# A change to a kernel

A Trainium2 kernel in raw Bass. Each change is traced through the code before it is run; then its result is given, and at the end why.

## The inputs

From the reference program:

~~~python
kernel_name = 'mk_pixart_resid_d4_seqx_r8_2682c3'
~~~

The reference program's inputs, by name, type and shape:

~~~text
x: float32 [2, 512, 128]
ctx_1024: float32 [2, 77, 128]
cond_1024: float32 [2, 128]
mask_BxS_bf0: bool [2, 512]
mask_BxS2_bf0: bool [2, 77]
L0_xcond_W_att: float32 [256, 128]
L0_xcond_V_att: float32 [128, 1]
L0_xcond_Wi: float32 [256, 384]
L0_xcond_Uh: float32 [128, 384]
L0_xcond_b: float32 [384]
L0_ffn_ws1: float32 [128, 128]
L0_ffn_bs1: float32 [128]
L0_ffn_ws2: float32 [128, 128]
L0_ffn_bs2: float32 [128]
L0_ffn_We1: float32 [31, 128, 128]
L0_ffn_Be1: float32 [31, 128]
L0_ffn_We2: float32 [31, 128, 128]
L0_ffn_Be2: float32 [31, 128]
L0_ffn_Wr: float32 [128, 31]
L0_ffn_br: float32 [31]
L1_xcond_n1_w: float32 [6, 256, 128]
L1_xcond_n1_b: float32 [6, 256]
L1_xcond_n2_w: float32 [6, 256, 128]
L1_xcond_n2_b: float32 [6, 256]
L1_xcond_n3_w: float32 [6, 256, 128]
L1_xcond_n3_b: float32 [6, 256]
L1_xcond_qkv_w: float32 [6, 384, 128]
L1_xcond_so_w: float32 [6, 128, 128]
L1_xcond_cq_w: float32 [6, 128, 128]
L1_xcond_ck_w: float32 [6, 128, 128]
L1_xcond_cv_w: float32 [6, 128, 128]
L1_xcond_co_w: float32 [6, 128, 128]
L1_xcond_f1_w: float32 [6, 512, 128]
L1_xcond_f1_b: float32 [6, 512]
L1_xcond_f2_w: float32 [6, 128, 512]
L1_xcond_f2_b: float32 [6, 128]
L1_ffn_w1: float32 [512, 128]
L1_ffn_b1: float32 [512]
L1_ffn_w2: float32 [128, 512]
L1_ffn_b2: float32 [128]
L2_xcond_q_mu: float32 [1, 1, 128]
L2_xcond_q_logsig: float32 [1, 1, 128]
L2_xcond_lnkv_g: float32 [128]
L2_xcond_lnkv_b: float32 [128]
L2_xcond_lnq_g: float32 [128]
L2_xcond_lnq_b: float32 [128]
L2_xcond_lnm_g: float32 [128]
L2_xcond_lnm_b: float32 [128]
L2_xcond_lnp_g: float32 [128]
L2_xcond_lnp_b: float32 [128]
L2_xcond_wk: float32 [128, 128]
L2_xcond_bk: float32 [128]
L2_xcond_wv: float32 [128, 128]
L2_xcond_bv: float32 [128]
L2_xcond_wq: float32 [128, 128]
L2_xcond_bq: float32 [128]
L2_xcond_wu: float32 [128, 128]
L2_xcond_bu: float32 [128]
L2_xcond_w1: float32 [128, 128]
L2_xcond_b1: float32 [128]
L2_xcond_w2: float32 [128, 128]
L2_xcond_b2: float32 [128]
L2_ffn_gate_w: float32 [128, 64]
L2_ffn_shared_gate_w: float32 [128, 1]
L2_ffn_shared_gate_up_w: float32 [128, 512]
L2_ffn_shared_down_w: float32 [256, 128]
L2_ffn_expert_gate_up_w: float32 [64, 128, 128]
L2_ffn_expert_down_w: float32 [64, 64, 128]
L3_xcond_attn1_wq: float32 [128, 1024]
L3_xcond_attn1_wk: float32 [128, 1024]
L3_xcond_attn1_wv: float32 [128, 1024]
L3_xcond_attn1_wo: float32 [1024, 128]
L3_xcond_attn1_bo: float32 [128]
L3_xcond_attn2_wq: float32 [128, 1024]
L3_xcond_attn2_wk: float32 [128, 1024]
L3_xcond_attn2_wv: float32 [128, 1024]
L3_xcond_attn2_wo: float32 [1024, 128]
L3_xcond_attn2_bo: float32 [128]
L3_xcond_ff_w1: float32 [128, 1024]
L3_xcond_ff_b1: float32 [1024]
L3_xcond_ff_w2: float32 [512, 128]
L3_xcond_ff_b2: float32 [128]
L3_xcond_norm1_w: float32 [128, 256]
L3_xcond_norm1_b: float32 [256]
L3_xcond_norm2_w: float32 [128, 256]
L3_xcond_norm2_b: float32 [256]
L3_xcond_norm3_w: float32 [128, 256]
L3_xcond_norm3_b: float32 [256]
L3_ffn_gate_w: float32 [8, 128]
L3_ffn_gate_b: float32 [8]
L3_ffn_w1: float32 [8, 128, 512]
L3_ffn_b1: float32 [8, 512]
L3_ffn_w2: float32 [8, 512, 128]
L3_ffn_b2: float32 [8, 128]
~~~

## The kernel

This version passes the check below. Parts that the changes do not touch are left out, as marked.

~~~python
import math
from collections import namedtuple
from contextlib import ExitStack, contextmanager
import numpy as np
import concourse.bass as bass
from concourse import mybir
F32 = mybir.dt.float32
BF16 = mybir.dt.bfloat16
U8 = mybir.dt.uint8
ALU = mybir.AluOpType
ACT = mybir.ActivationFunctionType
AX = mybir.AxisListType
P = 128
B, T, D = 2, 512, 128
NT = B * T // P
TPB = T // P
S = 77
# ... lines 18 to 34 left out
def offsets(layout):
    out, at = {}, 0
# ... lines 37 to 40 left out
def part(tile, layout, name):
    at, n = offsets(layout)[0][name]
    return tile[:, at:at + n]
@contextmanager
def stage(nc, names):
    with ExitStack() as ctx:
        sems = namedtuple("Semaphores", names)(*[ctx.enter_context(nc.semaphore(nc.get_next_instruction_name() + n))
                                                 for n in names.split()])
        with nc.Block() as block:
            yield block, sems
        for sem in sems:
            nc.gpsimd.sem_clear(sem)
        nc.all_engine_barrier()
class Shared:
    pass
def sbuf(ctx, nc, name, shape, dt=F32):
    return ctx.enter_context(nc.sbuf_tensor(nc.get_next_instruction_name() + name, shape, dt))
def layer_norm(nc, k, src, outT, scale=None, shift=None, keep=None):
# ... lines 59 to 119 left out
def recurrence(nc, k, small, nT, hist):
# ... lines 121 to 123 left out
    with ExitStack() as ctx:
# ... lines 125 to 131 left out
        h, total, inv, rh, tr, tz, hh, z, zc, zh, m = (v2[n] for n in "h total inv rh tr tz hh z zc zh m".split())
        rec, pre = v3["rec"], v3["pre"]
        att, sco, rec_r, rec_zh = (k.ps[:, n, :] for n in range(4))
        R, Z, H = 1, 0, 2
# ... lines 136 to 155 left out
        with stage(nc, "m_ready zh_ready h_ready h_saved att_in tanh_done scores exp_done recr_ps reczh_ps "
# ... lines 157 to 159 left out
            def _(e):
# ... lines 161 to 163 left out
                with e.Fori(0, T, GSTEP) as t:
                    for u in range(GSTEP):
# ... lines 166 to 172 left out
                        e.matmul(rec_zh[:, B:2 * B], uh[:, H * P:(H + 1) * P], h[:], start=False, stop=True,
                                 skip_group_check=True).then_inc(s.reczh_ps, 1)
# ... lines 175 to 200 left out
            def _(e):
# ... lines 202 to 204 left out
                with e.Fori(0, T, GSTEP) as t:
                    for u in range(GSTEP):
# ... lines 207 to 235 left out
                        e.tensor_tensor(zh[:], z[:], h[:], ALU.mult).then_inc(s.zh_ready, 1)
                        e.wait_ge(s.zc_done, n)
                        e.wait_ge(s.hh_done, n)
                        e.tensor_tensor(m[:], hh[:], zc[:], ALU.mult).then_inc(s.m_ready, 1)
# ... lines 240 to 242 left out
                        e.tensor_tensor(h[:], m[:], zh[:], ALU.add).then_inc(s.h_ready, 1)
# ... lines 244 to 251 left out
def router(nc, k, nT, wr, E, top, gates, bias=None, normed=False, capacity=None, gate_col=None):
    W = wr.shape[1]
    with ExitStack() as ctx:
# ... lines 255 to 260 left out
        wide = lambda v: v.unsqueeze(2).to_broadcast([P, NT, E])
# ... lines 262 to 264 left out
        with stage(nc, "logits step exps counts") as (block, s):
            @block.tensor
            def _(e):
# ... lines 268 to 271 left out
                if capacity is not None:
                    e.wait_ge(s.step, n_mask)
                    for i in range(NT):
                        for j in range(i + 1):
                            mm = e.matmul(psp[:, i // TPB, i % TPB, :], k.tri if j == i else k.ones, mask[:, j, :],
                                          start=(i % TPB == 0 and j == 0), stop=(j == i), skip_group_check=True)
# ... lines 278 to 283 left out
            def _(e):
                done = [0]
                def link(ins):
                    done[0] += 1
                    ins.then_inc(s.step, 1)
# ... lines 289 to 291 left out
                if bias is not None:
                    for b in range(B):
                        link(e.tensor_tensor(lgb[:, b], psl[:, b], bias.unsqueeze(1).to_broadcast([P, TPB, W]), ALU.add))
# ... lines 295 to 297 left out
                link(e.tensor_reduce(red[:, 0, :], lg[:, :, 0:E], AX.X, ALU.max))
                if gate_col is not None:
                    e.tensor_scalar(lg[:, :, E:W], lg[:, :, E:W], -1.0, None, ALU.mult)
                link(e.tensor_tensor(lg[:, :, 0:E], lg[:, :, 0:E], wide(red[:, 0, :]), ALU.subtract))
                e.wait_ge(s.exps, 1)
                link(e.tensor_reduce(red[:, 1, :], lg[:, :, 0:E], AX.X, ALU.add))
                link(e.reciprocal(red[:, 2, :], red[:, 1, :]))
                link(e.tensor_tensor(pr[:], lg[:, :, 0:E], wide(red[:, 2, :]), ALU.mult))
# ... lines 306 to 308 left out
                link(e.tensor_tensor(gates[:, 0:NT, 0:E], pr[:], mask[:], ALU.mult))
                if normed:
                    link(e.tensor_reduce(red[:, 3, :], best[:, :, 0:top], AX.X, ALU.add))
                    link(e.reciprocal(red[:, 0, :], red[:, 3, :]))
                    link(e.tensor_tensor(gates[:, 0:NT, 0:E], gates[:, 0:NT, 0:E], wide(red[:, 0, :]), ALU.mult))
                if capacity is not None:
# ... lines 315 to 318 left out
                    link(e.tensor_tensor(gates[:, 0:NT, 0:E], gates[:, 0:NT, 0:E], keep[:], ALU.mult))
                if gate_col is not None:
                    link(e.tensor_scalar(lg[:, :, E:W], lg[:, :, E:W], 1.0, None, ALU.add))
# ... lines 322 to 326 left out
def experts(nc, k, nT, acc, gates, blocks, b2x, func):
    with ExitStack() as ctx:
# ... lines 329 to 334 left out
        with stage(nc, "turned gt biased summed up act down " + " ".join(f"load{u}" for u in range(EU))) as (block, s):
# ... lines 336 to 346 left out
            def _(e):
                for i in range(NT):
                    e.transpose(tile(down[0], i)[0:NE, :], gates[:, i, 0:NE], k.ident).then_inc(s.turned, 1)
                e.wait_ge(s.gt, 2)
                for i in range(NT):
                    mm = e.matmul(tile(down[1], i), gT[:, i * P:(i + 1) * P], b2x, start=(i % TPB == 0), stop=True,
                                  skip_group_check=True)
                mm.then_inc(s.biased, 1)
                with e.Fori(0, NE // EU) as turn:
                    n = turn * EU
                    for u in range(EU):
# ... lines 358 to 362 left out
                        if v == 1:
                            for x in (u - 1, u):
                                for b in range(B):
                                    e.wait_ge(s.act, 2 * n + 2 * x + b + 1)
                                    e.wait_ge(s.summed, 8 * n + (8 * x + 4 * b - 4 if x else 4 * b + 1))
                                    for i in range(TPB * b, TPB * (b + 1)):
                                        mm = e.matmul(tile(down[x % 2], i), hid[x % 2][:, i * P:(i + 1) * P],
                                                      w[x][:, P:2 * P], start=(i % TPB == 0), stop=True, skip_group_check=True)
                                    mm.then_inc(s.down, 1)
            @block.scalar
            def _(e):
                for b in range(B):
                    e.wait_ge(s.turned, TPB * (b + 1))
                    e.activation(gT[:, b * T:(b + 1) * T], down[0][0:NE, b, :], ACT.Copy).then_inc(s.gt, 1)
# ... lines 377 to 385 left out
            def _(e):
                e.wait_ge(s.biased, 1)
                for i in range(NT):
                    e.tensor_tensor(acc[:, i, :], acc[:, i, :], tile(down[1], i), ALU.add).then_inc(s.summed, 1)
                with e.Fori(0, NE // EU) as turn:
                    n = turn * EU
                    for u in range(EU):
                        for i in range(NT):
                            if i % TPB == 0:
                                e.wait_ge(s.down, 2 * n + 2 * u + i // TPB + 1)
                            e.wait_ge(s.summed, 8 * n + 8 * u + i + 1)
                            e.scalar_tensor_tensor(acc[:, i, :], tile(down[u % 2], i), gates[:, i, bass.ds(n + u, 1)],
                                                   acc[:, i, :], ALU.mult, ALU.add).then_inc(s.summed, 1)
NPAIR = 34
def gated_experts(nc, k, nT, acc, gates, blocks):
    with ExitStack() as ctx:
# ... lines 402 to 408 left out
        with stage(nc, "load0 load1 gate up act hidden down summed") as (block, s):
# ... lines 410 to 419 left out
            def _(e):
                with e.Fori(0, NPAIR // 2) as turn:
                    for u in range(2):
# ... lines 423 to 427 left out
                        for b in range(B):
                            e.wait_ge(s.hidden, 4 * turn + 2 * u + b + 1)
                            e.wait_ge(s.summed, 32 * turn + 16 * u + 8 * b + 8)
                            for i in range(TPB * b, TPB * (b + 1)):
                                for x in range(2):
                                    mm = e.matmul(tile(down[x], i), hid[u][64 * x:64 * x + 64, i * P:(i + 1) * P],
                                                  w[u][64 * x:64 * x + 64, 2 * P:3 * P], start=(i % TPB == 0), stop=True,
                                                  skip_group_check=True)
# ... lines 436 to 444 left out
            def _(e):
                for i in range(16):
                    e.memset(lead[:, i:i + 1], 0.0).then_inc(s.summed, 1)
                with e.Fori(0, NPAIR // 2) as turn:
                    for u in range(2):
                        for b in range(B):
                            e.wait_ge(s.act, 4 * turn + 2 * u + b + 1)
                            e.wait_ge(s.up, 4 * turn + 2 * u + b + 1)
                            e.tensor_tensor(hid[u][:, b * T:(b + 1) * T], sil[:, b * T:(b + 1) * T], up[:, b, :],
                                            ALU.mult).then_inc(s.hidden, 1)
                        for b in range(B):
                            e.wait_ge(s.down, 4 * turn + 2 * u + b + 1)
                            for x in range(2):
                                for i in range(TPB * b, TPB * (b + 1)):
                                    e.wait_ge(s.summed, 32 * turn + 16 * u + 8 * b + 4 * x + i % TPB + (13 if x else 5))
                                    e.scalar_tensor_tensor(acc[:, i, :], tile(down[x], i),
                                                           gates[:, i, bass.ds(turn * 4 + (2 * u + x), 1)],
                                                           acc[:, i, :], ALU.mult, ALU.add).then_inc(s.summed, 1)
HG = 4
NH = 16
# ... lines 465 to 469 left out
ROWS_ALL = 66
def rotate(e, dst, x_ps, xs_ps, cos, sin, tmp, step, base):
    e.tensor_tensor(tmp, xs_ps, sin, ALU.mult).then_inc(step, 1)
    e.tensor_tensor(dst, x_ps, cos, ALU.mult).then_inc(step, 1)
    e.wait_ge(step, base + 2)
    return e.tensor_tensor(dst, dst, tmp, ALU.add)
def project_rotated(nc, k, jobs, vjob, parts_dram):
    with ExitStack() as ctx:
# ... lines 478 to 482 left out
        with stage(nc, "made rots rotated rounded rest last stored0 stored1 sent vmade vkept") as (block, s):
            @block.tensor
            def _(e):
                for n, (_, w, ws, src, c, m) in enumerate(todo):
# ... lines 487 to 489 left out
                    e.matmul(k.ps[:, 2 * (n % 2) + 1, 0:m], ws, src[:, c:c + m], start=True, stop=True).then_inc(s.made, 1)
# ... lines 491 to 495 left out
            def _(e):
                for n, (j, _, _, _, c, m) in enumerate(todo):
                    e.wait_ge(s.made, n + 1)
                    if n >= 2:
                        e.wait_ge(s.rotated, n - 1)
                    rotate(e, flat[j][:, c:c + m], k.ps[:, 2 * (n % 2), 0:m], k.ps[:, 2 * (n % 2) + 1, 0:m],
                           k.cos[:, 0:m], k.sin[:, 0:m], tmp[:, n % 2, 0:m], s.rots, 2 * n).then_inc(s.rotated, 1)
            @block.scalar
            def _(e):
                for n, (j, _, _, _, c, m) in enumerate(todo):
                    e.wait_ge(s.rotated, n + 1)
                    e.activation(part3[j][:, 0, c:c + m], flat[j][:, c:c + m], ACT.Copy).then_inc(s.rounded, 1)
                    e.wait_ge(s.rest, n + 1)
                    e.activation(part3[j][:, 1, c:c + m], flat[j][:, c:c + m], ACT.Copy).then_inc(s.rounded, 1)
                for n, (_, rows, dst) in enumerate(vparts):
                    e.wait_ge(s.vmade, n + 1)
                    e.activation(dst, k.ps[0:rows, 4 + n % 4, 0:P].rearrange("p (h c) -> p h c", c=8),
                                 ACT.Copy).then_inc(s.vkept, 1)
            @block.gpsimd
            def _(e):
                for n, (j, _, _, _, c, m) in enumerate(todo):
                    e.wait_ge(s.rounded, 2 * n + 1)
                    e.tensor_tensor(flat[j][:, c:c + m], flat[j][:, c:c + m], part3[j][:, 0, c:c + m],
                                    ALU.subtract).then_inc(s.rest, 1)
                    e.wait_ge(s.rounded, 2 * n + 2)
                    e.wait_ge(s.rest, n + 1)
                    e.tensor_tensor(part3[j][:, 2, c:c + m], flat[j][:, c:c + m], part3[j][:, 1, c:c + m],
                                    ALU.subtract).then_inc(s.last, 1)
            @block.sync
            def _(e):
                ends = 0
                for n, (_, _, _, cols, dst, order) in enumerate(jobs):
                    ends += len(cols)
                    m = sum(x for _, x in cols)
                    e.wait_ge(s.last, ends)
                    e.wait_ge(s.rounded, 2 * ends)
                    e.dma_start(parts_dram[n, :, :, 0:m].rearrange("r p t -> p r t"), part3[n][:, :, 0:m]).then_inc((s.stored0, s.stored1)[n], 16)
                for n, (_, _, _, cols, dst, order) in enumerate(jobs):
                    m = sum(x for _, x in cols)
                    e.wait_ge((s.stored0, s.stored1)[n], 16)
                    for r, which in enumerate(order):
# ... lines 537 to 543 stand in the diff
    NK = sum(n for _, n, _ in keys[0])
# ... lines 545 to 555 stand in the diff
                    b, g = units[m]
                    k0 = keys[b][0][0]
                    for j in range(4):
                        h = 4 * g + j
                        at = TPB * per * m + per * i + (j if per == 4 else 0)
                        if at >= 2 and (per == 4 or j == 0):
                            e.wait_ge(s.mred, at - 1)
                        c = 0 if per == 4 else j * NK
                        mm = e.matmul(k.ps[:, at % 2, c:c + NK], qS[0:ROWS_QK, h, b * T + i * P:b * T + (i + 1) * P],
                                      kS[0:ROWS_QK, h, k0:k0 + NK], start=(per == 4 or j == 0), stop=True,
                                      skip_group_check=True)
                        if per == 4 or j == 3:
                            mm.then_inc(s.mps, 1)
                def turn_max(m):
                    e.wait_ge(s.split, m + 1)
# ... lines 571 to 577 stand in the diff
                    n, x = steps[t]
                    b, g = units[n]
                    _, cnt, vi = keys[b][x]
                    e.wait_ge(s.prob, 2 * t + 2)
                    if n and x == 0:
                        e.wait_ge(s.kept, n)
                    for j in range(4):
# ... lines 585 to 598 stand in the diff
                            e.wait_ge(s.prob, 2 * t - 1 + p)
                        for j in (2 * p, 2 * p + 1):
                            mm = e.matmul(k.ps[0:cnt, 2 + j, :], kS[0:ROWS_ALL, 4 * g + j, k0:k0 + cnt],
# ... lines 602 to 628 stand in the diff
                    for p in range(2):
                        e.wait_ge(s.sc, 2 * t + p + 1)
                        if t >= 2:
                            e.wait_ge(s.av, t - 1)
                        e.activation(prob[0:cnt, t % 2, 2 * p:2 * p + 2, :], k.ps[0:cnt, 2 + 2 * p:4 + 2 * p, :], ACT.Exp,
# ... lines 634 to 676 stand in the diff
                    for g in range(HG):
                        mm = e.matmul(k.ps[:, b, :], k.gather[:, g * P:(g + 1) * P], out[:, g, b * T:(b + 1) * T],
                                      start=(g == 0), stop=(g == HG - 1))
# ... lines 680 to 689 stand in the diff
                    e.wait_ge(s.sums, b + 1)
                    e.reciprocal(inv[:, b, :], k.ps[:, b, :]).then_inc(s.inv, 1)
# ... lines 692 to 698 stand in the diff
        @block.tensor
        def _(e):
            for i in range(NT):
                for c in range(n_c):
                    mm = e.matmul(k.ps[:, i // TPB, (i % TPB) * P:(i % TPB + 1) * P], src[c][:, i * P:(i + 1) * P], w[c],
                                  start=(i % TPB == 0 and c == 0), stop=(c == n_c - 1), skip_group_check=True)
                if i % TPB == TPB - 1:
                    mm.then_inc(s.made, 1)
        @block.vector
        def _(e):
            for b in range(B):
                a = acc[:, TPB * b:TPB * (b + 1), :]
                e.wait_ge(s.made, b + 1)
                e.tensor_tensor(a, a, k.ps[:, b, :].rearrange("p (i d) -> p i d", d=D), ALU.add).then_inc(s.summed, 1)
            if rows is not None:
                for b in range(B):
                    a = acc[:, TPB * b:TPB * (b + 1), :]
                    e.wait_ge(s.summed, b + 1)
                    e.tensor_tensor(a, a, rows.unsqueeze(1).to_broadcast([P, TPB, D]), ALU.add).then_inc(s.summed, 1)
def hidden_layer(nc, k, w, bias, nT, out, func):
    units = [(c, b) for c in range(len(w)) for b in range(B)]
    with stage(nc, "made kept") as (block, s):
        @block.tensor
        def _(e):
            for n, (c, b) in enumerate(units):
                if n >= 8:
                    e.wait_ge(s.kept, n - 7)
                e.matmul(k.ps[:, n % 8, :], w[c], nT[:, b * T:(b + 1) * T], start=True, stop=True).then_inc(s.made, 1)
        @block.scalar
        def _(e):
            for n, (c, b) in enumerate(units):
                e.wait_ge(s.made, n + 1)
                e.activation(out[c][:, b * T:(b + 1) * T], k.ps[:, n % 8, :], func, bias=bias[c]).then_inc(s.kept, 1)
def transformer(nc, k, small, z, ctxT, layers, masks, rows, sel_dram):
    with ExitStack() as ctx:
# ... lines 734 to 736 left out
        qS = sbuf(ctx, nc, "qS", [ROWS_ALL, NH, B * T], BF16)
        kS = sbuf(ctx, nc, "kS", [ROWS_ALL, NH, B * T], BF16)
        cS = sbuf(ctx, nc, "cS", [ROWS_ALL, NH, B * S], BF16)
        V = sbuf(ctx, nc, "V", [P, NT, 16, 32])
        mrow = sbuf(ctx, nc, "mrow", [1, B * (T + S)], BF16)
        m8 = sbuf(ctx, nc, "m8", [1, B * (T + S)], U8)
        f2b = sbuf(ctx, nc, "f2b", [P, D])
        sel = sbuf(ctx, nc, "sel", [P, 2 * HG * P])
        identb = sbuf(ctx, nc, "identb", [P, P], BF16)
        k.gather, k.widen, k.identb = sel[:, 0:HG * P], sel[:, HG * P:], identb[:]
        parts_dram = nc.dram_tensor("parts", (2, 3, P, B * T), BF16).ap()
        max_dram = nc.dram_tensor("maxima", (B * HG, 8, T), BF16).ap()
        nT = k.nT
        W = lambda n: part(w, LAYER, n)
        with stage(nc, "load filled zeroed ones bias sent") as (block, s):
            @block.sync
            def _(e):
# ... lines 754 to 758 left out
                for h in range(NH):
                    e.dma_start(kS[ROW_MASK:ROW_MASK + 1, h, :], mrow[:, 0:B * T]).then_inc(s.sent, 16)
                    e.dma_start(cS[ROW_MASK:ROW_MASK + 1, h, :], mrow[:, B * T:]).then_inc(s.sent, 16)
                e.wait_ge(s.load, 48)
                e.wait_ge(s.sent, 16 * 2 * NH)
            @block.gpsimd
            def _(e):
                e.memset(V[:], 0.0).then_inc(s.zeroed, 1)
                e.wait_ge(s.zeroed, 1)
                e.memset(V[:, :, :, 8:9], 1.0).then_inc(s.ones, 1)
            @block.scalar
            def _(e):
                e.activation(identb[:], k.ident, ACT.Copy).then_inc(s.ones, 1)
            @block.vector
            def _(e):
                e.memset(qS[32:ROWS_QK], 1.0).then_inc(s.filled, 1)
                e.memset(kS[32:ROWS_QK], 0.0).then_inc(s.filled, 1)
                e.memset(cS[32:ROWS_QK], 0.0).then_inc(s.filled, 1)
                e.memset(kS[ROW_MAX:ROWS_ALL], 1.0).then_inc(s.filled, 1)
                e.memset(cS[ROW_MAX:ROWS_ALL], 1.0).then_inc(s.filled, 1)
                e.wait_ge(s.load, 48)
                e.tensor_scalar(mrow[:], m8[:], -1e30, None, ALU.mult).then_inc(s.bias, 1)
        tok = [(b * T, T) for b in range(B)]
        cols = [(b * S, S) for b in range(B)]
        vtok = [(nT[:, i * P:(i + 1) * P], P, V[:, i, :, 0:8]) for i in range(NT)]
        vctx = [(ctxT[:, b * S:(b + 1) * S], S, V[0:S, b, :, 0:8]) for b in range(B)]
        keys = [[(b * T + i * P, P, TPB * b + i) for i in range(TPB)] for b in range(B)]
        ckeys = [[(b * S, S, b)] for b in range(B)]
        lo = lambda n, c: (W(n)[:, c * P:(c + 1) * P])
        inv_sqrt = 1.0 / math.sqrt(8.0)
        with nc.Fori(0, 6) as layer:
            with stage(nc, "load") as (block, s):
                @block.sync
                def _(e):
                    e.dma_start(w[:], layers[layer]).then_inc(s.load, 16)
                    e.dma_start(f2b[:], rows[layer].to_broadcast([P, D])).then_inc(s.load, 16)
                    e.wait_ge(s.load, 32)
            modulation(nc, k, [W("n1"), W("n2"), W("n3")], [W("nb1"), W("nb2"), W("nb3")], mod)
            col = lambda n, c: [mod[:, n, c, b:b + 1] for b in range(B)]
            layer_norm(nc, k, z, nT, col(0, 0), col(0, 1))
            project_rotated(nc, k, [(W("k"), W("ks"), nT, tok, kS, K_PARTS), (W("q"), W("qs"), nT, tok, qS, Q_PARTS)],
# ... lines 800 to 816 stand in the diff
                hidden_layer(nc, k, [lo("f1", c) for c in range(4)], [W("f1b")[:, c:c + 1] for c in range(4)], nT,
                             [hid[:, c, :] for c in range(4)], ACT.Gelu)
                project_out(nc, k, [lo("f2", c) for c in range(4)], [hid[:, c, :] for c in range(4)], z, f2b[:])
def add_stream(nc, x, z):
    with stage(nc, "added") as (block, s):
        @block.vector
        def _(e):
            e.tensor_tensor(x[:], x[:], z[:], ALU.add).then_inc(s.added, 1)
ROUND = 12582912.0
F1 = 512
def quantized_net(nc, k, x, w1T, w2T, rows):
    b1, b2 = part(rows, ROWS, "f_b1"), part(rows, ROWS, "f_b2")
    with ExitStack() as ctx:
        w1 = sbuf(ctx, nc, "w1", [P, F1])
        w2 = sbuf(ctx, nc, "w2", [P, 4, D])
        w1q = sbuf(ctx, nc, "w1q", [P, F1], BF16)
        w2q = sbuf(ctx, nc, "w2q", [P, 4, D], BF16)
        wsum = sbuf(ctx, nc, "wsum", [P, 2])
        wall = sbuf(ctx, nc, "wall", [P, 2])
        wscale = sbuf(ctx, nc, "wscale", [P, 2])
        xr = sbuf(ctx, nc, "xr", [P, NT, D])
        xq = sbuf(ctx, nc, "xq", [P, NT, D], BF16)
        xqT = sbuf(ctx, nc, "xqT", [P, B * T], BF16)
        hid = sbuf(ctx, nc, "hid", [P, NT, F1])
        hq = sbuf(ctx, nc, "hq", [P, NT, F1], BF16)
        hqT = sbuf(ctx, nc, "hqT", [P, 4, B * T], BF16)
        sq = sbuf(ctx, nc, "sq", [P, F1])
        ms = sbuf(ctx, nc, "ms", [P, NT])
        am = sbuf(ctx, nc, "am", [P, NT])
        sc = sbuf(ctx, nc, "sc", [P, NT])
        back = sbuf(ctx, nc, "back", [P, NT])
        identb = sbuf(ctx, nc, "identb", [P, P], BF16)
        psb = k.psb
        with stage(nc, "load abs total step") as (block, s):
            @block.sync
# ... lines 852 to 859 left out
            def _(e):
                done = [0]
                def link(ins):
                    done[0] += 1
                    ins.then_inc(s.step, 1)
                    e.wait_ge(s.step, done[0])
                e.wait_ge(s.load, 32)
                e.tensor_reduce(wsum[:, 0:1], w1[:], AX.X, ALU.add, apply_absolute_value=True).then_inc(s.abs, 1)
                e.tensor_reduce(wsum[:, 1:2], w2[:], AX.XY, ALU.add, apply_absolute_value=True).then_inc(s.abs, 1)
                e.tensor_copy(identb[:], k.ident)
                e.wait_ge(s.total, 1)
                link(e.tensor_scalar(wall[:], k.ps[:, 0, 0:2], 1.0 / (D * F1), EPS, ALU.mult, ALU.max))
                link(e.reciprocal(wscale[:], wall[:]))
                for n, (w, q) in enumerate(((w1[:], w1q[:]), (w2[:], w2q[:]))):
                    link(e.tensor_scalar(w, w, wscale[:, n:n + 1], ROUND, ALU.mult, ALU.add))
                    link(e.tensor_scalar(w, w, ROUND, 1.0, ALU.subtract, ALU.min))
                    link(e.tensor_scalar(q, w, -1.0, None, ALU.max))
        def quantize(src, dst, width, n):
            with stage(nc, "sq maxed eps rstd amax step norm") as (block, s):
# ... lines 879 to 889 left out
                def _(e):
                    done = [0]
                    def link(ins):
                        done[0] += 1
                        ins.then_inc(s.step, 1)
                        e.wait_ge(s.step, done[0])
                    e.wait_ge(s.sq, NT)
                    e.tensor_scalar(k.var[:], ms[:], 1.0 / width, EPS, ALU.mult, ALU.add).then_inc(s.eps, 1)
                    e.wait_ge(s.rstd, 1)
                    for i in range(NT):
                        e.tensor_scalar(src[:, i, :], src[:, i, :], k.rstd[:, i:i + 1], None, ALU.mult).then_inc(s.norm, 1)
                    e.wait_ge(s.norm, NT)
                    link(e.tensor_reduce(am[:], src[:], AX.X, ALU.max, apply_absolute_value=True))
                    link(e.tensor_scalar(am[:], am[:], 1e-5, None, ALU.max))
                    link(e.reciprocal(sc[:], am[:]))
                    link(e.tensor_scalar(sc[:], sc[:], 127.0, None, ALU.mult))
                    link(e.tensor_scalar(back[:], am[:], 1.0 / 127.0, wall[:, n:n + 1], ALU.mult, ALU.mult))
                    for i in range(NT):
                        e.tensor_scalar(src[:, i, :], src[:, i, :], sc[:, i:i + 1], ROUND, ALU.mult, ALU.add).then_inc(s.norm, 1)
# ... lines 909 to 911 left out
        with stage(nc, "copied") as (block, s):
# ... lines 913 to 916 left out
        with stage(nc, "turned kept made scaled biased act") as (block, s):
            @block.tensor
            def _(e):
                e_b = lambda i: psb[:, i // 4, (i % 4) * P:(i % 4 + 1) * P]
                for i in range(NT):
                    e.transpose(e_b(i), xq[:, i, :], identb[:]).then_inc(s.turned, 1)
                for i in range(NT):
                    e.wait_ge(s.kept, i // TPB + 1)
                    if i >= 6:
                        e.wait_ge(s.scaled, i - 5)
                    e.matmul(k.ps[:, 2 + i % 6, :], xqT[:, i * P:(i + 1) * P], w1q[:], start=True, stop=True).then_inc(s.made, 1)
            @block.scalar
            def _(e):
                for b in range(B):
                    e.wait_ge(s.turned, TPB * (b + 1))
                    e.activation(xqT[:, b * T:(b + 1) * T], psb[:, b, 0:T], ACT.Copy).then_inc(s.kept, 1)
                for i in range(NT):
                    e.wait_ge(s.scaled, i + 1)
                    e.activation(hid[:, i, :], hid[:, i, :], ACT.Gelu).then_inc(s.act, 1)
            @block.vector
            def _(e):
                for i in range(NT):
                    e.wait_ge(s.made, i + 1)
                    e.scalar_tensor_tensor(hid[:, i, :], k.ps[:, 2 + i % 6, :], back[:, i:i + 1], b1, ALU.mult,
                                           ALU.add).then_inc(s.scaled, 1)
        quantize(hid, hq, F1, 1)
        with stage(nc, "turned kept made scaled summed") as (block, s):
            units = [(c, b) for c in range(4) for b in range(B)]
            @block.tensor
            def _(e):
                for n, (c, b) in enumerate(units):
                    if n >= 4:
                        e.wait_ge(s.kept, n - 3)
                    for i in range(TPB):
                        mm = e.transpose(psb[:, n % 4, i * P:(i + 1) * P], hq[:, TPB * b + i, c * P:(c + 1) * P], identb[:])
                    mm.then_inc(s.turned, 1)
                e.wait_ge(s.kept, 8)
                for i in range(NT):
                    for c in range(4):
                        mm = e.matmul(k.ps[:, 4 + i // TPB, (i % TPB) * P:(i % TPB + 1) * P], hqT[:, c, i * P:(i + 1) * P],
                                      w2q[:, c, :], start=(i % TPB == 0 and c == 0), stop=(c == 3), skip_group_check=True)
                mm.then_inc(s.made, 1)
            @block.scalar
            def _(e):
                for n, (c, b) in enumerate(units):
                    e.wait_ge(s.turned, n + 1)
                    e.activation(hqT[:, c, b * T:(b + 1) * T], psb[:, n % 4, 0:T], ACT.Copy).then_inc(s.kept, 1)
            @block.vector
            def _(e):
                e.wait_ge(s.made, 1)
                for i in range(NT):
                    e.scalar_tensor_tensor(xr[:, i, :], k.ps[:, 4 + i // TPB, (i % TPB) * P:(i % TPB + 1) * P],
                                           back[:, i:i + 1], b2, ALU.mult, ALU.add).then_inc(s.scaled, 1)
                e.wait_ge(s.scaled, NT)
                e.tensor_tensor(x[:], x[:], xr[:], ALU.add).then_inc(s.summed, 1)
def slots(nc, k, small, x, noise_T, ctx_tok, weights, rows):
    R = lambda n: part(rows, ROWS, n)
    with ExitStack() as ctx:
        w = sbuf(ctx, nc, "w", [P, sum(n for _, n in SLOT)])
        W = lambda n: part(w, SLOT, n)
# ... lines 977 to 989 left out
        at = sbuf(ctx, nc, "at", [P, B, T])
# ... lines 991 to 997 left out
        with stage(nc, "load") as (block, s):
# ... lines 999 to 1002 left out
        with stage(nc, "step var rstd turned kept kmade vmade kkept vumade sig") as (block, s):
            @block.vector
            def _(e):
# ... lines 1006 to 1011 left out
                e.tensor_scalar(va[0:S, :], mv[0:S, :, 1], EPS, None, ALU.add).then_inc(s.var, 1)
                e.wait_ge(s.rstd, 1)
                for b in range(B):
                    e.tensor_scalar(xn[0:S, b, :], ctx_tok[0:S, b, :], mv[0:S, b, 0:1], rs[0:S, b:b + 1], ALU.subtract,
                                    ALU.mult).then_inc(s.step, 1)
                for b in range(B):
                    e.tensor_tensor(both[:, b, :], R("xcls")[:, b * D:(b + 1) * D], R("s_b2"), ALU.add).then_inc(s.step, 1)
# ... lines 1019 to 1027 left out
            def _(e):
# ... lines 1029 to 1031 left out
                mm.then_inc(s.turned, 1)
                e.wait_ge(s.kept, 1)
# ... lines 1034 to 1036 left out
                for b in range(B):
                    mm = e.matmul(k.ps[0:S, 4, b * D:(b + 1) * D], vT[:, b * S:(b + 1) * S], W("wu"), start=(b == 0),
                                  stop=True, skip_group_check=True)
                mm.then_inc(s.vumade, 1)
            @block.scalar
            def _(e):
                e.wait_ge(s.turned, 1)
                e.activation(cn[:], k.ps[:, 0, 0:B * S], ACT.Identity, scale=W("lnkv_g"), bias=W("lnkv_b")).then_inc(s.kept, 1)
# ... lines 1045 to 1050 left out
                e.activation(hid[:], noise_T, ACT.Identity, scale=sig[:], bias=W("q_mu")).then_inc(s.sig, 1)
        with stage(nc, "turned kept") as (block, s):
            @block.tensor
            def _(e):
                for i in range(NT):
                    mm = e.transpose(k.ps[:, i // TPB, (i % TPB) * P:(i % TPB + 1) * P], hid[:, i * P:(i + 1) * P], k.ident)
                mm.then_inc(s.turned, 1)
            @block.vector
            def _(e):
                e.wait_ge(s.turned, 1)
                for b in range(B):
                    e.tensor_copy(sl[:, TPB * b:TPB * (b + 1), :],
                                  k.ps[:, b, :].rearrange("p (i d) -> p i d", d=D)).then_inc(s.kept, 1)
        pair = lambda v: [v, v]
        with nc.Fori(0, 3):
            layer_norm(nc, k, sl, sT, pair(W("lnq_g")), pair(W("lnq_b")))
            with stage(nc, "qmade qkept logits step exps upd inv") as (block, s):
                @block.tensor
                def _(e):
# ... lines 1070 to 1075 left out
                    for b in range(B):
                        e.wait_ge(s.step, 3 * B + b + 1)
                        for i in range(TPB):
                            mm = e.matmul(k.ps[:, 4 + 2 * b + i // 2, (i % 2) * 256:(i % 2) * 256 + D + 1],
                                          at[0:S, b, i * P:(i + 1) * P], vu[0:S, b, :], start=(i % 2 == 0), stop=True,
                                          skip_group_check=True)
# ... lines 1082 to 1092 left out
                def _(e):
                    for b in range(B):
                        e.wait_ge(s.logits, b + 1)
                        e.tensor_reduce(iv[0:S, b:b + 1], k.ps[0:S, 2 + b, :], AX.X, ALU.max).then_inc(s.step, 1)
                        e.wait_ge(s.step, 2 * b + 1)
                        e.tensor_scalar(mx[0:S, b:b + 1], iv[0:S, b:b + 1], -math.sqrt(D), None, ALU.mult).then_inc(s.step, 1)
# ... lines 1099 to 1101 left out
                    for b in range(B):
                        e.wait_ge(s.step, 2 * B + b + 1)
                        e.tensor_scalar(at[0:S, b, :], at[0:S, b, :], iv[0:S, b:b + 1], 1e-8, ALU.mult, ALU.add).then_inc(s.step, 1)
                    for b in range(B):
                        e.wait_ge(s.upd, b + 1)
                        ps = k.ps[:, 4 + 2 * b:6 + 2 * b, :].rearrange("p c (i d) -> p (c i) d", i=2)
                        e.reciprocal(ic[:, TPB * b:TPB * (b + 1)].unsqueeze(2), ps[:, :, D:D + 1]).then_inc(s.inv, 1)
                        e.wait_ge(s.inv, 10 * b + 1)
                        for i in range(TPB):
                            n = TPB * b + i
                            e.scalar_tensor_tensor(sl[:, n, :], ps[:, i, 0:D], ic[:, n:n + 1], sl[:, n, :], ALU.mult,
                                                   ALU.add).then_inc(s.inv, 1)
                        e.wait_ge(s.inv, 10 * b + 5)
                        for i in range(TPB):
                            n = TPB * b + i
                            e.tensor_tensor(sl[:, n, :], sl[:, n, :], R("bu"), ALU.add).then_inc(s.inv, 1)
# ... lines 1118 to 1122 left out
            with stage(nc, "step stats aggr var rstd norm out") as (block, s):
                @block.vector
                def _(e):
# ... lines 1126 to 1141 left out
                    wide = lambda n: R(n).unsqueeze(1).to_broadcast([P, NT, D])
# ... lines 1143 to 1151 left out
def attention3(nc, k, srcT, keysT, keys, wq, wk, wv, wo, bo, x):
    nk = len(keys[0])
    NKB = sum(n for _, n in keys[0])
    with ExitStack() as ctx:
        q = sbuf(ctx, nc, "q", [P, 2, T])
        kk = sbuf(ctx, nc, "kk", [P, 2, T])
        V = sbuf(ctx, nc, "V", [P, nk, NH3 * DH3])
        weights = sbuf(ctx, nc, "weights", [P, 3, NH3 * DH3])
        wos = sbuf(ctx, nc, "wos", [P, 8, D])
        nmax = sbuf(ctx, nc, "nmax", [P, 2, TPB, P])
        prob = sbuf(ctx, nc, "prob", [P, 2, nk, T])
        o = sbuf(ctx, nc, "o", [P, TPB, NH3 * DH3])
        inv = sbuf(ctx, nc, "inv", [P, 2, TPB])
# ... lines 1165 to 1177 left out
        for b in range(B):
            with stage(nc, "vmade vkept qk qkept maxps max turned sc prob av inv norm") as (block, s):
# ... lines 1180 to 1224 left out
                def _(e):
# ... lines 1226 to 1229 left out
                    for h in range(NH3):
# ... lines 1231 to 1234 left out
                        for x_, (_, cnt) in enumerate(keys[b]):
                            e.wait_ge(s.sc, nk * h + x_ + 1)
                            e.activation(prob[0:cnt, u, x_, :], k.ps[0:cnt, 4 + x_, :], ACT.Exp,
                                         scale=1.0 / math.sqrt(DH3)).then_inc(s.prob, 1)
# ... lines 1239 to 1267 left out
def glu_net(nc, k, nT, w, x, rows):
    W = lambda n: part(w, CROSS3, n)
# ... lines 1270 to 1297 left out
def model(nc, A, out, start=0, stop=8):
    with ExitStack() as ctx:
# ... lines 1300 to 1314 left out
        ps = ctx.enter_context(nc.psum_tensor("ps", [P, 8, 512], F32))
        k.ps = ps[:]
        k.psb = ps[:].bitcast(BF16)
        g_ = lambda n: part(small, SMALL, n)
        R = lambda n: part(rows, ROWS, n)
# ... lines 1320 to 1360 left out
        if start <= 6 < stop:
            layer_norm(nc, k, x, nT, keep=z)
            with ExitStack() as c:
                w = sbuf(c, nc, "w3", [P, sum(n for _, n in CROSS3)])
                W = lambda n: part(w, CROSS3, n)
# ... lines 1366 to 1398 left out
def laid_out(a):
    f = np.float32
    z = lambda *s: np.zeros(s, f)
    def pack(layout, parts):
        out = z(P, sum(n for _, n in layout))
        at = 0
# ... lines 1405 to 1411 left out
    ctx, cond = a["ctx_1024"], a["cond_1024"]
    half = 4
    inv = 1.0 / 10000.0 ** (np.arange(half, dtype=f) / half)
# ... lines 1415 to 1436 left out
    cut = lambda c: slice(c * P, (c + 1) * P)
# ... lines 1438 to 1453 left out
    for i in range(6):
        g = lambda n: a["L1_xcond_" + n][i]
        q, kk, v = (g("qkv_w")[cut(n)] for n in range(3))
        layers.append(pack(LAYER, dict(
# ... lines 1458 to 1460 left out
            co=spread_rows(g("co_w").T), f1=g("f1_w").T,
# ... lines 1462 to 1495 left out
~~~

## The check

Each version is built for the chip and then run in the instruction-level simulator with its race detector on. The run must end, and the outputs must be finite and agree with the reference within bounds. A version can fail by a data race, a semaphore race, a deadlock, NaN or inf, wrong values, a read of memory that it has not written, or a refusal by the build. The simulator fills memory that was never written with NaN and refuses most reads of bytes that still belong to an earlier tile.

## Change 1, to the kernel above

~~~diff
--- before.py
+++ after.py
@@ -537,7 +537,7 @@
                         e.dma_start(dst[8 * r:8 * r + 8, :, 0:m],
                                     parts_dram[n, which, :, 0:m].rearrange("(h d) t -> d h t", d=8)).then_inc(s.sent, 16)
                 e.wait_ge(s.sent, 16 * len(Q_PARTS) * len(jobs))
-def attend(nc, k, qS, kS, keys, V, out, scale, max_dram):
+def attend(nc, k, qS, kS, keys, V, out, scale, max_dram, ahead):
     units = [(b, g) for b in range(B) for g in range(HG)]
     NU = len(units)
     nk = len(keys[0])
@@ -545,11 +545,12 @@
     per = 1 if 4 * NK <= 512 else 4
     steps = [(n, x) for n in range(NU) for x in range(nk)]
     with ExitStack() as ctx:
-        nmax = sbuf(ctx, nc, "nmax", [P, 2, TPB, 4])
-        nmax2 = sbuf(ctx, nc, "nmax2", [P, 2, TPB, 2, 4], BF16)
-        mrow = sbuf(ctx, nc, "mrow", [8, 2, T], BF16)
+        nmax = sbuf(ctx, nc, "nmax", [P, ahead, TPB, 4])
+        nmax2 = sbuf(ctx, nc, "nmax2", [P, ahead, TPB, 2, 4], BF16)
+        mrow = sbuf(ctx, nc, "mrow", [8, ahead, T], BF16)
         prob = sbuf(ctx, nc, "prob", [P, 2, 4, T])
-        with stage(nc, "mps mred high split turned mrow stored sent0 sent1 sc prob av kept") as (block, s):
+        with stage(nc, "mps mred high split turned mrow stored0 stored1 sc prob av kept " + " ".join(f"sent{m}" for m in range(NU))) as (block, s):
+            sent = [s.sent0, s.sent1, s.sent2, s.sent3, s.sent4, s.sent5, s.sent6, s.sent7]
             @block.tensor
             def _(e):
                 def max_scores(m, i):
@@ -571,7 +572,7 @@
                     if m:
                         e.wait_ge(s.mrow, m)
                     for i in range(TPB):
-                        mm = e.transpose(k.psb[0:8, 7, i * P:(i + 1) * P], nmax2[:, m % 2, i, :, :].rearrange("p r j -> p (r j)"),
+                        mm = e.transpose(k.psb[0:8, 7, i * P:(i + 1) * P], nmax2[:, m % ahead, i, :, :].rearrange("p r j -> p (r j)"),
                                          k.identb)
                     mm.then_inc(s.turned, 1)
                 def weigh(t):
@@ -585,14 +586,15 @@
                         mm = e.matmul(k.ps[32 * j:32 * j + 32, 6, :], V[0:cnt, vi, 4 * g + j, :], prob[0:cnt, t % 2, j, :],
                                       start=(x == 0), stop=(x == nk - 1), skip_group_check=True)
                     mm.then_inc(s.av, 1)
-                for m in range(2):
+                for m in range(ahead):
                     for i in range(TPB):
                         max_scores(m, i)
+                for m in range(ahead):
                     turn_max(m)
                 for t, (n, x) in enumerate(steps):
                     b, g = units[n]
                     if x == 0:
-                        e.wait_ge((s.sent0, s.sent1)[n % 2], 16 * (n // 2 + 1))
+                        e.wait_ge(sent[n], 16)
                     k0, cnt, _ = keys[b][x]
                     for p in range(2):
                         if t:
@@ -602,27 +604,27 @@
                                           qS[0:ROWS_ALL, 4 * g + j, b * T:(b + 1) * T], start=True, stop=True,
                                           skip_group_check=True)
                         mm.then_inc(s.sc, 1)
-                    if n + 2 < NU:
+                    if n + ahead < NU:
                         for i in range(TPB):
                             if i % nk == x:
-                                max_scores(n + 2, i)
+                                max_scores(n + ahead, i)
                     if t:
                         weigh(t - 1)
-                    if x == nk - 1 and n + 2 < NU:
-                        turn_max(n + 2)
+                    if x == nk - 1 and n + ahead < NU:
+                        turn_max(n + ahead)
                 weigh(len(steps) - 1)
             @block.scalar
             def _(e):
                 def keep_max(m):
                     e.wait_ge(s.turned, m + 1)
-                    if m >= 2:
-                        e.wait_ge(s.stored, 16 * (m - 1))
-                    e.activation(mrow[:, m % 2, :], k.psb[0:8, 7, 0:T], ACT.Copy).then_inc(s.mrow, 1)
+                    if m >= ahead:
+                        e.wait_ge((s.stored0, s.stored1)[(m - ahead) % 2], 16 * ((m - ahead) // 2 + 1))
+                    e.activation(mrow[:, m % ahead, :], k.psb[0:8, 7, 0:T], ACT.Copy).then_inc(s.mrow, 1)
                 def keep_out(n):
                     b, g = units[n]
                     e.wait_ge(s.av, nk * (n + 1))
                     e.activation(out[:, g, b * T:(b + 1) * T], k.ps[:, 6, :], ACT.Copy).then_inc(s.kept, 1)
-                for m in range(2):
+                for m in range(ahead):
                     keep_max(m)
                 for t, (n, x) in enumerate(steps):
                     cnt = keys[units[n][0]][x][1]
@@ -634,43 +636,47 @@
                                      scale=scale).then_inc(s.prob, 1)
                     if x == 0 and n:
                         keep_out(n - 1)
-                        if n + 1 < NU:
-                            keep_max(n + 1)
+                        if n - 1 + ahead < NU:
+                            keep_max(n - 1 + ahead)
                 keep_out(NU - 1)
             @block.vector
             def _(e):
                 for m in range(NU):
-                    if m >= 2:
-                        e.wait_ge(s.turned, m - 1)
+                    if m >= ahead:
+                        e.wait_ge(s.turned, m - ahead + 1)
                     for i in range(TPB):
                         for j in range(per):
                             at = TPB * per * m + per * i + j
                             e.wait_ge(s.mps, at + 1)
                             if per == 4:
-                                ins = e.tensor_reduce(nmax[:, m % 2, i, j:j + 1], k.ps[:, at % 2, 0:NK], AX.X, ALU.max,
+                                ins = e.tensor_reduce(nmax[:, m % ahead, i, j:j + 1], k.ps[:, at % 2, 0:NK], AX.X, ALU.max,
                                                       negate=True)
                             else:
-                                ins = e.tensor_reduce(nmax[:, m % 2, i, :], k.ps[:, at % 2, 0:4 * NK].rearrange(
+                                ins = e.tensor_reduce(nmax[:, m % ahead, i, :], k.ps[:, at % 2, 0:4 * NK].rearrange(
                                     "p (j n) -> p j n", j=4), AX.X, ALU.max, negate=True)
                             ins.then_inc(s.mred, 1)
                     e.wait_ge(s.mred, TPB * per * (m + 1))
-                    e.tensor_copy(nmax2[:, m % 2, :, 0, :], nmax[:, m % 2, :, :]).then_inc(s.high, 1)
+                    e.tensor_copy(nmax2[:, m % ahead, :, 0, :], nmax[:, m % ahead, :, :]).then_inc(s.high, 1)
                     e.wait_ge(s.high, m + 1)
-                    e.tensor_tensor(nmax2[:, m % 2, :, 1, :], nmax[:, m % 2, :, :], nmax2[:, m % 2, :, 0, :],
+                    e.tensor_tensor(nmax2[:, m % ahead, :, 1, :], nmax[:, m % ahead, :, :], nmax2[:, m % ahead, :, 0, :],
                                     ALU.subtract).then_inc(s.split, 1)
             @block.sync
             def _(e):
+                def store(m):
+                    e.wait_ge(s.mrow, m + 1)
+                    e.dma_start(max_dram[m], mrow[:, m % ahead, :]).then_inc((s.stored0, s.stored1)[m % 2], 16)
+                store(0)
                 for m, (b, g) in enumerate(units):
-                    e.wait_ge(s.mrow, m + 1)
-                    e.dma_start(max_dram[m], mrow[:, m % 2, :]).then_inc(s.stored, 16)
-                    e.wait_ge(s.stored, 16 * (m + 1))
+                    if m + 1 < NU:
+                        store(m + 1)
+                    e.wait_ge((s.stored0, s.stored1)[m % 2], 16 * (m // 2 + 1))
                     e.dma_start(qS[ROW_MAX:ROW_MAX + 2, 4 * g:4 * g + 4, b * T:(b + 1) * T],
-                                max_dram[m].rearrange("(r j) t -> r j t", r=2)).then_inc((s.sent0, s.sent1)[m % 2], 16)
-def over_sums(nc, k, out):
+                                max_dram[m].rearrange("(r j) t -> r j t", r=2)).then_inc(sent[m], 16)
+def project_heads(nc, k, w, out, acc):
     units = [(b, g) for b in range(B) for g in range(HG)]
     with ExitStack() as ctx:
         inv = sbuf(ctx, nc, "inv", [P, B, T])
-        with stage(nc, "sums inv wide scaled") as (block, s):
+        with stage(nc, "sums inv wide scaled made summed") as (block, s):
             @block.tensor
             def _(e):
                 for b in range(B):
@@ -680,10 +686,17 @@
                     mm.then_inc(s.sums, 1)
                 for n, (b, g) in enumerate(units):
                     e.wait_ge(s.inv, b + 1)
-                    if n >= 6:
-                        e.wait_ge(s.scaled, n - 5)
-                    e.matmul(k.ps[:, 2 + n % 6, :], k.widen[:, g * P:(g + 1) * P], inv[:, b, :], start=True,
+                    if n >= 4:
+                        e.wait_ge(s.scaled, n - 3)
+                    e.matmul(k.ps[:, 2 + n % 4, :], k.widen[:, g * P:(g + 1) * P], inv[:, b, :], start=True,
                              stop=True).then_inc(s.wide, 1)
+                for b in range(B):
+                    e.wait_ge(s.scaled, HG * (b + 1))
+                    for i in range(TPB * b, TPB * (b + 1)):
+                        for g in range(HG):
+                            mm = e.matmul(k.ps[:, 6 + b, (i % TPB) * P:(i % TPB + 1) * P], out[:, g, i * P:(i + 1) * P], w[g],
+                                          start=(i % TPB == 0 and g == 0), stop=(g == HG - 1), skip_group_check=True)
+                    mm.then_inc(s.made, 1)
             @block.vector
             def _(e):
                 for b in range(B):
@@ -692,7 +705,11 @@
                 for n, (b, g) in enumerate(units):
                     o = out[:, g, b * T:(b + 1) * T]
                     e.wait_ge(s.wide, n + 1)
-                    e.tensor_tensor(o, o, k.ps[:, 2 + n % 6, :], ALU.mult).then_inc(s.scaled, 1)
+                    e.tensor_tensor(o, o, k.ps[:, 2 + n % 4, :], ALU.mult).then_inc(s.scaled, 1)
+                for b in range(B):
+                    a = acc[:, TPB * b:TPB * (b + 1), :]
+                    e.wait_ge(s.made, b + 1)
+                    e.tensor_tensor(a, a, k.ps[:, 6 + b, :].rearrange("p (i d) -> p i d", d=D), ALU.add).then_inc(s.summed, 1)
 def project_out(nc, k, w, src, acc, rows=None):
     n_c = len(w)
     with stage(nc, "made summed") as (block, s):
@@ -800,17 +817,15 @@
                             (W("v"), vtok), parts_dram)
             with ExitStack() as c2:
                 o = sbuf(c2, nc, "o", [P, HG, B * T])
-                attend(nc, k, qS, kS, keys, V, o, inv_sqrt, max_dram)
-                over_sums(nc, k, o)
-                project_out(nc, k, [lo("so", c) for c in range(HG)], [o[:, c, :] for c in range(HG)], z)
+                attend(nc, k, qS, kS, keys, V, o, inv_sqrt, max_dram, 2)
+                project_heads(nc, k, [lo("so", c) for c in range(HG)], o, z)
             layer_norm(nc, k, z, nT, col(1, 0), col(1, 1))
             project_rotated(nc, k, [(W("ck"), W("cks"), ctxT, cols, cS, K_PARTS), (W("cq"), W("cqs"), nT, tok, qS, Q_PARTS)],
                             (W("cv"), vctx), parts_dram)
             with ExitStack() as c2:
                 o = sbuf(c2, nc, "o", [P, HG, B * T])
-                attend(nc, k, qS, cS, ckeys, V, o, inv_sqrt, max_dram)
-                over_sums(nc, k, o)
-                project_out(nc, k, [lo("co", c) for c in range(HG)], [o[:, c, :] for c in range(HG)], z)
+                attend(nc, k, qS, cS, ckeys, V, o, inv_sqrt, max_dram, 4)
+                project_heads(nc, k, [lo("co", c) for c in range(HG)], o, z)
             layer_norm(nc, k, z, nT, col(2, 0), col(2, 1))
             with ExitStack() as c2:
                 hid = sbuf(c2, nc, "hid", [P, 4, B * T])
~~~

### Trace

**Step 1. Hunks in order.**
- `attend` gains `ahead`. `nmax`, `nmax2` and `mrow` get `ahead` slots. `stored` becomes `stored0/stored1`, and `sent0/sent1` become eight semaphores.
- Tensor: `turn_max` reads slot `m % ahead`. The prologue runs all `max_scores` first, then all `turn_max`. The per-unit wait is `sent[n]` at 16, and later work targets unit `n + ahead`.
- Scalar: `keep_max` uses slot `m % ahead` of `mrow`, waits on a parity `stored` semaphore, and is called for `n - 1 + ahead`.
- Vector: slots `m % ahead`, wait `turned >= m - ahead + 1`.
- Sync: a `store(m)` helper, with `store(m + 1)` issued before the `stored` wait and the send of unit m.
- `over_sums` and one `project_out` merge into `project_heads`: banks 0-1 sums, 2-5 widening, 6-7 projection.
- Call sites: self attention passes 2, cross attention passes 4.

**Step 2. Shapes.** B=2 and HG=4, so NU=8 and the eight names `sent0..sent7` match the list. Self attention has four key blocks of 128, so nk=4, NK=512, per=4, 32 steps. Cross attention has NK=77, 4*77=308, so per=1, nk=1, 8 steps. At `ahead` 4, `mrow` grows from 2048 to 4096 bytes, and `nmax` and `nmax2` grow by 128 bytes each. The growth is small and the total cannot be formed, so no space sum is made.

**Step 3. Does the split prologue stall or overwrite a slot?** For ahead=2, tensor issues max scores for m=0 and 1. Each use of bank `at % 2` waits `mred >= at - 1`. Vector has no `turned` wait for m=0 or 1, so it drains these, then emits `high` and `split`. `turn_max(0)` waits split 1; `turn_max(1)` waits split 2 and mrow 1. Scalar's `keep_max(0)` supplies mrow 1 after turned 1. At ahead=4 the same chain runs to mrow 4. The prologue ends with mrow equal to `ahead`.

**Step 4. Slot reuse in nmax and nmax2.** Vector's unit m waits `turned >= m - ahead + 1`, which is the completion of the transposes that read unit m-ahead. That count also implies `split` for that unit, so the old `nmax` slot has been read. Both arrays are covered by that line.

**Step 5. Stored parity.** `store(m+2)` is issued in trip m+1, after trip m waited `(stored0, stored1)[m % 2] >= 16 * (m // 2 + 1)`. So one DMA at most is in flight per parity semaphore. The DMA page warns that two DMAs sharing a semaphore can fill each other's count; that does not arise here. Scalar's wait for m-ahead uses the same values and covers the old `mrow` slot.

**Step 6. Can sync's run-ahead store be satisfied in self attention (ahead=2)?** Sync runs:
- `store(0)` waits mrow 1. Met.
- Trip m=0: `store(1)` waits mrow 2. Met by the prologue's `keep_max(1)`. Then stored0 at 16, then the send into `sent0`.
- Trip m=1: `store(2)` waits `mrow >= 3`. Only after that do the stored1 wait and the send into `sent1` follow.

Who raises mrow to 3? That is `keep_max(2)`. Scalar calls it through `if x == 0 and n:` with `keep_max(n - 1 + ahead)`. For n=0 the condition is false. For n=1 the argument is 1-1+2 = 2. So it is called at t=4 (n=1, x=0).

**Step 7. What stands before that call on the scalar queue?** At t=4 the exponentials come first: `e.wait_ge(s.sc, 2 * t + p + 1)`, that is sc >= 9 and then 10. The `keep_max` call stands after the p loop. The scalar queue is in order, so `keep_max(2)` is not reached while sc is below 9.

**Step 8. Who raises sc to 9?** Tensor's steps t=0 to 3 give two increments each, so 8. The ninth comes from t=4. There x is 0, so `e.wait_ge(sent[n], 16)` with n=1 stands before the score matmuls. `sent1` is raised only by the send in sync's trip m=1, which stands behind `store(2)`.

The circle is:
- sync waits mrow 3, which needs scalar's `keep_max(2)`;
- scalar waits sc 9, which needs tensor's unit 1 scores;
- tensor waits sent1, which needs sync to pass `store(2)`.

Can another increment break it? `mrow` is incremented only in `keep_max`, `sc` only by the score matmuls, and `sent[1]` only by that DMA. Tensor has issued `turn_max(2)` by t=3, so `turned` is 3 and not the blocker; scalar simply has not arrived at the call. The earlier order was free of the circle because its trip m=1 needed only mrow 2 before sending.

**Step 9. Does ahead=4 have the same circle?** The prologue gives mrow 4. Trip m=1 needs mrow 3, trip m=2 needs mrow 4. Trip m=3 needs mrow 5 from `keep_max(4)`, called at n=1 once unit 1's exponentials are done, which needs `sent1` only. Cross attention has slack and closes, but it runs after self attention in each layer.

**Step 10. project_heads.** Widening uses banks 2-5 with `scaled >= n - 3`. Projection of batch b waits `scaled >= 4(b+1)`, so all four g of that batch are scaled. Banks 6 and 7 are disjoint from those that vector still reads, and `start` is set only at the first matmul in each bank. Vector's add waits `made >= b + 1`. Tensor's wait for scaled 8 depends on wides already issued. No fault appears, and the dropped `rows` branch was not used by these two calls.

**Step 11. Weighing.** The storing and slot semaphores are sound, and cross attention has enough lead. The circle in Step 8 holds on every schedule, in the first self attention of the first transformer layer, at unit 1. No race was found ahead of it. The forecast is that tensor, scalar and sync stop on sent1, sc 9 and mrow 3, and the run does not end.

Verdict before the run: it deadlocks (chance of passing: 2 in 100).

### Result

The version deadlocked.

~~~text
DeadlockException: Deadlock detected!
simulate(): machine quiescent with 17 timeline(s) still parked — deadlock:
  core 0 I-2525: parked on SemWait { wait: SyncWait { sync_type: semaphore, id: 207, ant_name: Some("I-2365sent1"), wait_mode: sem_ge_imm, wait_value: Some(16), wait_reg: None }, receive_overhead_ns: 12 }
  core 0 I-3068: parked on SemWait { wait: SyncWait { sync_type: semaphore, id: 202, ant_name: Some("I-2360sc"), wait_mode: sem_ge_imm, wait_value: Some(9), wait_reg: None }, receive_overhead_ns: 4 }
  core 0 I-3382: parked on SemWait { wait: SyncWait { sync_type: semaphore, id: 194, ant_name: Some("I-2352mps"), wait_mode: sem_ge_imm, wait_value: Some(49), wait_reg: None }, receive_overhead_ns: 7 }
[cut]
~~~

## Trying a fix

Step 8 found this circle. `sent1` at 16 is tensor's wait for unit 1, `sc` at 9 is scalar's; `mps` at 49 is vector's for unit 3, whose maxima tensor has not reached. Sync's line is cut. A lead of 3 puts `keep_max(2)` in the prologue.

~~~diff
--- before.py
+++ after.py
@@ -818,5 +818,5 @@
             with ExitStack() as c2:
                 o = sbuf(c2, nc, "o", [P, HG, B * T])
-                attend(nc, k, qS, kS, keys, V, o, inv_sqrt, max_dram, 2)
+                attend(nc, k, qS, kS, keys, V, o, inv_sqrt, max_dram, 3)
                 project_heads(nc, k, [lo("so", c) for c in range(HG)], o, z)
             layer_norm(nc, k, z, nT, col(1, 0), col(1, 1))
~~~

Trip m needs `keep_max(m + 1)`, which scalar calls in unit m - 1, after `sent[m - 1]` from the trip before, so no circle remains. Slot waits follow `ahead`, and with lead 3 the odd `stored` parity still counts the right store. The tiles stay smaller than in cross attention with 4, which built. The remaining risk is a fault in cross attention or `project_heads`, which the run had not reached. Chance of passing: 91 in 100.

The patched version passed the check.

The pass confirms that a lead of 3 opens the circle. It also runs `ahead` 4 and `project_heads` unchanged; the patched version was not run on a chip. The patch cures the fault, keeps the early store and gives up the lead of 2: self attention's `mrow` takes 3072 bytes. `attend` would still hang at 2, but no printed call passes it. The forecast's "Trip m" holds for m=2 to 6, since `keep_max(1)` and `keep_max(2)` are in the prologue and trip 7 stores nothing, and `prob` is equal, not smaller.

## Why change 1 failed

An item moved ahead on an in-order queue brings its wait with it, so nothing that satisfies the wait may depend on an item now behind it. The rule comes from the order of the queues and the counts. Before the change, sync stored and sent unit 1 needing only mrow 2, which the prologue supplied.

A chip would hang too (not run): the waits can never be met, and the Trainium skill's page on debugging hangs lists an unsatisfiable set of semaphore waits as a cause.

The trace in hindsight. The forecast was right. Step 8 decided it; steps 6 and 7 supplied the first two waits. The trace does not mention vector's park on `mps`, which agrees with its order: 16 increments per unit give 48 after units 0 to 2. The first run left steps 9 and 10 untested, since the stop came first. The patched version keeps the store order, `ahead` 4 in cross attention and `project_heads`, so its pass supports both steps in the simulator. No second fault showed.

To carry over. When a producer queue is made to run one unit ahead, compare the wait inside the early item with what the prologue supplies at the smallest depth passed in. Then check whether the next increment depends on a send standing behind that wait.
